# A change to a kernel

A Trainium2 kernel in raw Bass. Each change is traced through the code before it is run; then its result is given, and at the end why.

## The inputs

From the reference program:

~~~python
kernel_name = 'mk_decoder_preln_d1_seqx_r4_14de15'
~~~

The reference program's inputs, by name, type and shape:

~~~text
x: float32 [16, 256, 256]
ctx_1024: float32 [16, 256, 256]
L0_attn_wq_w: float32 [256, 256]
L0_attn_wq_b: float32 [256]
L0_attn_wk_w: float32 [256, 256]
L0_attn_wk_b: float32 [256]
L0_attn_wv_w: float32 [256, 256]
L0_attn_wv_b: float32 [256]
L0_attn_wo_w: float32 [256, 256]
L0_attn_wo_b: float32 [256]
L0_attn_wqi_w: float32 [256, 64]
L0_attn_wqi_b: float32 [64]
L0_attn_wki_w: float32 [256, 64]
L0_attn_wki_b: float32 [64]
L0_ffn_Wg: float32 [256, 8]
L0_ffn_A: float32 [8, 256, 16]
L0_ffn_B: float32 [8, 16, 256]
~~~

## The kernel

This version passes the check below. Parts that the changes do not touch are left out, as marked.

~~~python
from contextlib import ExitStack
import concourse.bass as bass
from concourse import mybir
F32 = mybir.dt.float32
BF16 = mybir.dt.bfloat16
U32 = mybir.dt.uint32
ALU = mybir.AluOpType
ACT = mybir.ActivationFunctionType
AX = mybir.AxisListType
BATCH, SEQ, DIM = 16, 256, 256
HEADS, DH = 16, 16
IDX, TOPK, ASSOC = 64, 64, 128
EXPERTS, RANK = 8, 16
P = 128
TT = SEQ // P
HALVES = DIM // P
UNITS = HEADS // 2
GROUPS = HEADS // 4
PARTS = 3
PROD = 6 * DH
MROW = PROD
CROW = PROD + PARTS
ROWS = {1: CROW, 2: CROW + 4 * PARTS}
WIDTH = {1: 512, 2: 384}
NEG = -1.0e30
EPS = 1e-5
SCALE = DH ** -0.5
Q_RUNS = ((0, 3, 0), (3, 2, 0), (5, 1, 0))
K_RUNS = ((0, 1, 0), (1, 1, 0), (2, 1, 0), (3, 1, 1), (4, 1, 1), (5, 1, 2))
RUNS = {"q1": Q_RUNS, "q2": Q_RUNS, "k1": K_RUNS, "k2": K_RUNS}
def schedule():
    A = [[[], [], []] for _ in range(UNITS)]
    B = [[[], [], []] for _ in range(UNITS)]
    A[0][0] += [("load_x", 1), ("misc_carry", None)]
    A[0][2] += [("values", 2, 3, -4)]
    A[1][0] += [("m_turn", 1, 1, -1), ("stack_read", "k2", -2)]
    A[1][1] += [("o_turn", 2, 0, -4)]
    A[1][2] += [("ln_stats", 1, 1), ("ctx_values", -2)]
    A[2][0] += [("m_load", 1, 1, -1)]
    A[2][1] += [("o_turn", 2, 1, -4)]
    A[2][2] += [("values", 1, 0, -1), ("ln_apply", 1, 1), ("x_residual", -4)]
    A[3][0] += [("q2_turn", -2), ("load_ctx", -1)]
    A[3][2] += [("m_split", 2, 0, -3), ("ln_stats", 3, -4), ("split_low", "q2", -2)]
    A[4][0] += [("xn_turn", 1, 1)]
    A[4][2] += [("values", 1, 1, -1), ("ln_apply", 3, -4), ("x_bias", 0)]
    A[5][0] += [("m_turn", 2, 0, -3), ("stack_write", "q2", -2)]
    A[5][1] += [("project", "q1", 1)]
    A[6][0] += [("m_load", 2, 0, -3), ("stack_read", "q2", -2)]
    A[6][1] += [("xn_turn", 3, -4)]
    A[6][2] += [("values", 1, 2, -1), ("split_low", "q1", 1)]
    A[7][0] += [("project", "k1", 1), ("hold", -3)]
    A[7][1] += [("experts_in", -4)]
    A[7][2] += [("m_split", 2, 1, -3), ("gate", -4)]
    B[0][0] += [("stack_write", "q1", 1)]
    B[0][1] += [("mask_turn", 0)]
    B[0][2] += [("values", 1, 3, -1), ("gate_weights", -4), ("split_low", "k1", 1)]
    B[1][0] += [("m_turn", 2, 1, -3)]
    B[1][1] += [("idx_project", 1)]
    B[1][2] += [("rotate_k", -1)]
    B[2][0] += [("m_load", 2, 1, -3), ("stack_read", "q1", 1), ("o_turn", 1, 0, -1)]
    B[2][1] += [("o_turn", 1, 1, -1)]
    B[2][2] += [("values", 2, 0, -3)]
    B[3][0] += [("stack_write", "k1", 1), ("idx_scores", 1)]
    B[3][1] += [("h_turn", -4)]
    B[3][2] += [("m_split", 1, 0, 0)]
    B[4][0] += [("o_features", -1)]
    B[4][1] += [("k2_turn", -1)]
    B[4][2] += [("values", 2, 1, -3), ("split_low", "k2", -1)]
    B[5][0] += [("out_proj", -1)]
    B[5][1] += [("m_turn", 1, 0, 0), ("stack_read", "k1", 1)]
    B[5][2] += [("ln_stats", 2, -1)]
    B[6][0] += [("m_load", 1, 0, 0), ("experts_out", -4), ("stack_write", "k2", -1)]
    B[6][1] += [("project_v", 1)]
    B[6][2] += [("values", 2, 2, -3)]
    B[7][2] += [("m_split", 1, 1, 0), ("ln_apply", 2, -1), ("rotate_q", -1)]
    for r, (slots, u, lag) in enumerate([(B, 3, 1), (B, 7, 1)] + [(A, u, 0) for u in range(6)]):
        slots[u][2].insert(0, ("topk", r, lag))
    steps = []
# ... lines 79 to 81 left out
    for u in range(UNITS):
        steps += B[u][0] + [("scores", 2, u, -3)] + B[u][1] + [("maxima", 1, u, 0)] + B[u][2]
    return steps
SCHEDULE = schedule()
USES_MISC = ("m_turn", "xn_turn", "project", "project_v", "idx_project", "idx_scores", "mask_turn", "o_turn",
             "o_features", "out_proj", "k2_turn", "q2_turn", "experts_in", "h_turn", "experts_out")
BANK = {s[:-1]: i % 2 for i, s in enumerate(s for s in SCHEDULE if s[0] in USES_MISC)}
LAGS = [s[-1] for s in SCHEDULE if s[-1] is not None]
FIRST = -max(LAGS)
LAST = BATCH - 1 - min(LAGS)
LOOP = 1 - min(LAGS)
TRIPS = (BATCH - max(LAGS) - LOOP) // 2
def decoder_layer(nc, x, ctx_in_dram, wq, wk, wv, wo, wi, bqk, bv, bo, bi, wgh, wb, rope_q, rope_k,
                  count_q, count_k, out):
    with ExitStack() as stack:
        def sb(name, shape, dt=F32):
            return stack.enter_context(nc.sbuf_tensor(name, shape, dt))
        def ps(name, shape, dt=F32):
            return stack.enter_context(nc.psum_tensor(name, shape, dt))
        def sem(name):
            return stack.enter_context(nc.semaphore(name))
        wq_sb, wk_sb, wv_sb, wo_sb = (sb(n, [P, HALVES, DIM]) for n in ("wq_sb", "wk_sb", "wv_sb", "wo_sb"))
        wi_sb = sb("wi_sb", [P, HALVES, 2 * IDX])
        wgh_sb = sb("wgh_sb", [P, HALVES, EXPERTS * RANK + EXPERTS])
        wb_sb = sb("wb_sb", [P, DIM])
        bqk_sb = sb("bqk_sb", [P, 4])
        bi_sb = sb("bi_sb", [IDX, 2])
        bv_sb, bo_sb = sb("bv_sb", [P, DIM]), sb("bo_sb", [P, DIM])
        rq_sb, rk_sb = sb("rq_sb", [P, 2, TT, DIM]), sb("rk_sb", [P, 2, TT, DIM])
        ident, ident_b = sb("ident", [P, P]), sb("ident_b", [P, P], BF16)
        causal_kq, causal_qk = sb("causal_kq", [P, 2, P], BF16), sb("causal_qk", [P, 2, P], BF16)
        eps_t, mhalf, one_t = (sb(n, [P, TT]) for n in ("eps_t", "mhalf", "one_t"))
        held_back = sb("held_back", [P, 1])
        eid = sb("eid", [P, EXPERTS])
        stk = {t: [sb(f"{t}_stack{i}", [P, HEADS, SEQ], BF16) for i in range(2)] for t in RUNS}
        parts = {t: sb(f"{t}_parts", [P, HALVES, PARTS, SEQ], BF16) for t in RUNS}
        rest = {t: sb(f"{t}_rest", [P, HALVES, SEQ]) for t in RUNS}
        vals = {a: [sb(f"vals{a}_{i}", [P, TT, HEADS, 32]) for i in range(2)] for a in (1, 2)}
# ... lines 120 to 130 left out
        rotated = {t: sb(f"rotated_{t}", [P, TT, DIM]) for t in ("q2", "k2")}
# ... lines 132 to 152 left out
        cw = sb("cw", [P, TT, EXPERTS])
        hid = sb("hid", [P, TT, EXPERTS * RANK])
        hidw, hT = sb("hidw", [P, TT, EXPERTS * RANK]), sb("hT", [P, SEQ])
        st = [ps(f"st{i}", [P, 512]) for i in range(3)]
        mx = [ps(f"mx{i}", [P, 512]) for i in range(2)]
        pv = ps("pv", [P, 2, SEQ])
        misc_banks = [ps(f"misc{i}", [P, 512]) for i in range(2)]
        scr = {t: nc.dram_tensor(f"scr_{t}", [HALVES, PARTS, P, SEQ], BF16).ap() for t in RUNS}
        m_scr = {a: [nc.dram_tensor(f"m_scr{a}_{g}", [PARTS * 8, SEQ], BF16).ap() for g in range(2)] for a in (1, 2)}
        loaded = sem("loaded")
        zeroed, consts = sem("zeroed"), sem("consts")
        x_loaded, ctx_loaded = sem("x_loaded"), sem("ctx_loaded")
        sp_ready = sem("sp_ready")
        xb_done = sem("xb_done")
        ln_bn = sem("ln_bn")
        ln_mv = {i: sem(f"ln_mv{i}") for i in (1, 2, 3)}
        ln_rstd = {i: sem(f"ln_rstd{i}") for i in (1, 2, 3)}
        ln_done = {i: sem(f"ln_done{i}") for i in (1, 2, 3)}
        turned = {i: sem(f"turned{i}") for i in (1, 3)}
# ... lines 172 to 200 left out
        x2_done = sem("x2_done")
        ra_done = {t: sem(f"ra_done_{t}") for t in ("q2", "k2")}
        rb_done = {t: sem(f"rb_done_{t}") for t in ("q2", "k2")}
        rot_done = {t: sem(f"rot_done_{t}") for t in ("q2", "k2")}
        gh_raw, gh_done = sem("gh_raw"), sem("gh_done")
        g_max = sem("g_max")
        g_step, g_exp = sem("g_step"), sem("g_exp")
        ht_raw, ht_done = sem("ht_raw"), sem("ht_done")
        fo_raw, y_done, stored = sem("fo_raw"), sem("y_done"), sem("stored")
        G_STEPS = 9
        def count(per, b, k):
            return min(b * per + k, BATCH * per) if isinstance(b, int) else b * per + k
        def some(per, b, k):
            return not isinstance(b, int) or b * per + k > 0
        def iterate(eng, handlers):
            def iteration(n, parity):
                for name, *args, lag in SCHEDULE:
                    if name not in handlers:
                        continue
                    if lag is None:
                        handlers[name](n)
                        continue
                    b = n + lag
                    if not (isinstance(b, int) and not 0 <= b < BATCH):
                        handlers[name](b, (parity + lag) % 2, *args)
            for n in range(FIRST, LOOP):
                iteration(n, n % 2)
            with eng.Fori(LOOP, LOOP + 2 * TRIPS - 1, 2) as n:
                iteration(n, LOOP % 2)
                iteration(n + 1, (LOOP + 1) % 2)
            for n in range(LOOP + 2 * TRIPS, LAST + 1):
                iteration(n, n % 2)
        def misc_of(*step):
            return misc_banks[BANK[step]]
        def st_of(a, h):
            return st[(h + 1) % 3 if a == 1 else h % 3]
        tok = "(t p) d -> p t d"
        LOADS = [(wq_sb, wq.rearrange("(f p) n -> p f n", p=P)), (wk_sb, wk.rearrange("(f p) n -> p f n", p=P)),
                 (wv_sb, wv.rearrange("(f p) n -> p f n", p=P)), (wo_sb, wo.rearrange("(f p) n -> p f n", p=P)),
                 (wi_sb, wi.rearrange("(f p) n -> p f n", p=P)), (wgh_sb, wgh.rearrange("(f p) n -> p f n", p=P)),
                 (wb_sb, wb), (rq_sb, rope_q.rearrange("c (t p) d -> p c t d", p=P)),
                 (rk_sb, rope_k.rearrange("c (t p) d -> p c t d", p=P)),
                 (bqk_sb, bqk), (bi_sb, bi)]
        LOADS += [(bv_sb, bv.partition_broadcast(P)), (bo_sb, bo.partition_broadcast(P))]
        for i in range(2):
            LOADS += [(stk["q2"][i][CROW:ROWS[2]], count_q), (stk["k2"][i][MROW:ROWS[2]], count_k),
                      (stk["k1"][i][MROW:CROW], count_k[0:PARTS])]
        block = stack.enter_context(nc.Block())
        @block.sync
        def _(sp):
            for n, (dst, src) in enumerate(LOADS):
                sp.dma_start(dst if isinstance(dst, bass.AP) else dst[:], src).then_inc(loaded, 16)
            def load_x(b, par):
                if some(1, b - 2, 1):
                    sp.wait_ge(xb_done, count(1, b - 2, 1))
                sp.sem_inc(sp_ready, 1)
                if some(1, b - 1, 1):
                    sp.wait_ge(ln_done[1], count(1, b - 1, 1))
                sp.sem_inc(sp_ready, 1)
                sp.dma_start(x_in[par][:], x[b].rearrange(tok, p=P)).then_inc(x_loaded, 16)
            def load_ctx(b, par):
                if some(1, b - 1, 1):
                    sp.wait_ge(rot_done["k2"], count(1, b - 1, 1))
                if some(1, b - 1, 1):
                    sp.wait_ge(v_done[2], count(1, b - 1, 1))
                sp.sem_inc(sp_ready, 1)
                sp.dma_start(ctx_t[:], ctx_in_dram[b].rearrange(tok, p=P)).then_inc(ctx_loaded, 16)
            def stack_write(b, par, t):
                if some(16 * len(RUNS[t]), b, 0):
                    sp.wait_ge(stk_done[t], count(16 * len(RUNS[t]), b, 0))
                sp.wait_ge(low_done[t], count(2, b, 2))
                for f in range(HALVES):
                    sp.dma_start(scr[t][f].rearrange("r p s -> p r s"), parts[t][:, f]).then_inc(scr_done[t], 16)
            def stack_read(b, par, t):
                a = int(t[1])
                if some(UNITS, b - 1, 0):
                    sp.wait_ge(st_ready[a], count(HEADS, b - 1, 0))
                sp.wait_ge(scr_done[t], count(16 * HALVES, b, 16 * HALVES))
                rows = scr[t].rearrange("f r (d g) s -> f (r d) (g s)", d=DH)
                for blk, n, part in RUNS[t]:
                    dst = stk[t][par][blk * DH:(blk + n) * DH].rearrange("p (f g) s -> p f (g s)", f=HALVES)
                    sp.dma_start(dst, rows[:, part * DH:(part + n) * DH].rearrange("f r s -> r f s"))\
                      .then_inc(stk_done[t], 16)
            def m_turn(b, par, a, g):
                sp.wait_ge(m_out[a], count(2, b, g + 1))
                sp.dma_start(m_scr[a][g], m_rows[a][g][:]).then_inc(m_written[a][g], 16)
            def m_load(b, par, a, g):
                sp.wait_ge(m_written[a][g], count(16, b, 16))
                sp.dma_start(stk[f"q{a}"][par][MROW:MROW + PARTS, 8 * g:8 * g + 8, :],
                             m_scr[a][g].rearrange("(r h) s -> r h s", r=PARTS)).then_inc(m_done[a][g], 16)
            def hold(b, par):
                if some(2, b - 1, 0):
                    sp.wait_ge(x2_done, count(1, b - 1, 0))
                sp.wait_ge(x1_done, count(1, b, 1))
                sp.dma_start(x1_held[par][:], x1[par][:]).then_inc(held, 16)
            def experts_out(b, par):
                sp.wait_ge(y_done, count(1, b, 1))
                sp.sem_inc(sp_ready, 1)
                sp.dma_start(out[b].rearrange(tok, p=P), y[:]).then_inc(stored, 16)
            iterate(sp, dict(load_x=load_x, load_ctx=load_ctx, stack_write=stack_write, stack_read=stack_read,
                             m_turn=m_turn, m_load=m_load, hold=hold, experts_out=experts_out))
            sp.wait_ge(stored, 16 * BATCH)
            for t in RUNS:
                sp.wait_ge(scr_done[t], 16 * HALVES * BATCH)
            for a in (1, 2):
                for g in range(2):
                    sp.wait_ge(m_written[a][g], 16 * BATCH)
        @block.gpsimd
        def _(pool):
            for a in (1, 2):
                for v in vals[a]:
                    pool.memset(v[:], 1.0)
            pool.memset(eps_t[:], EPS)
            pool.memset(mhalf[:], -0.5)
            pool.memset(one_t[:], 1.0)
            for t in (ident, ident_b, causal_kq, causal_qk):
                pool.memset(t[:], 0.0).then_inc(zeroed, 1)
            for e in range(EXPERTS):
                pool.memset(eid[:, e:e + 1], float(e))
            pool.wait_ge(zeroed, 4)
            for t in (ident, ident_b):
                pool.affine_select(out=t[:], in_=t[:], compare_op=ALU.not_equal, fill=1.0, base=0,
                                   pattern=[[-1, P]], channel_multiplier=1)
            pool.affine_select(out=causal_kq[:], in_=causal_kq[:], compare_op=ALU.is_ge, fill=NEG, base=0,
                               pattern=[[0, 2], [1, P]], channel_multiplier=-1)
            pool.affine_select(out=causal_qk[:], in_=causal_qk[:], compare_op=ALU.is_ge, fill=NEG, base=0,
                               pattern=[[0, 2], [-1, P]], channel_multiplier=1).then_inc(consts, 1)
            pool.wait_ge(loaded, 16 * len(LOADS))
            def ln_stats(b, par, i):
                if some(1, b, 0):
                    pool.wait_ge(ln_done[i], count(1, b, 0))
                pool.wait_ge(ln_mv[i], count(1, b, 1))
                pool.tensor_tensor(var_eps[i][:], mv[i][:, :, 1], eps_t[:], ALU.add).then_inc(ln_rstd[i], 1)
                pool.wait_ge(ln_rstd[i], count(2, b, 1))
                pool.tensor_tensor(rstd[i][:], var_eps[i][:], mhalf[:], ALU.pow).then_inc(ln_rstd[i], 1)
            def x_bias(b, par):
                if some(1, b - 2, 1):
                    pool.wait_ge(x1_done, count(1, b - 2, 1))
                pool.wait_ge(x_loaded, count(16, b, 16))
                pool.tensor_tensor(xb[par][:], x_in[par][:], bo_sb[:].unsqueeze(1).broadcast_to([P, TT, DIM]),
                                   ALU.add).then_inc(xb_done, 1)
            def split_low(b, par, t):
                if some(16 * HALVES, b, 0):
                    pool.wait_ge(scr_done[t], count(16 * HALVES, b, 0))
                pool.wait_ge(rest_done[t], count(1, b, 1))
                pool.tensor_tensor(parts[t][:, :, 1, :], rest[t][:],
                                   one_t[:].unsqueeze(2).broadcast_to([P, HALVES, SEQ]), ALU.mult).then_inc(low_done[t], 1)
                pool.wait_ge(low_done[t], count(2, b, 1))
                pool.tensor_tensor(parts[t][:, :, 2, :], rest[t][:], parts[t][:, :, 1, :], ALU.subtract)\
                    .then_inc(low_done[t], 1)
            def m_split(b, par, a, g):
                src, dst = neg_max[a][:, :, 8 * g:8 * g + 8], m_parts[a][g]
                one = one_t[:].unsqueeze(2).broadcast_to([P, TT, 8])
                if some(2, b - 1, g + 1):
                    pool.wait_ge(m_raw[a], count(2, b - 1, g + 1))
                pool.wait_ge(mx_done[a], count(HEADS, b, 8 * g + 8))
                pool.tensor_tensor(dst[:, :, 0:8], src, one, ALU.mult).then_inc(m_step[a], 1)
                pool.wait_ge(m_step[a], count(8, b, 4 * g + 1))
                pool.tensor_tensor(m_rest[a][:], src, dst[:, :, 0:8], ALU.subtract).then_inc(m_step[a], 1)
                pool.wait_ge(m_step[a], count(8, b, 4 * g + 2))
                pool.tensor_tensor(dst[:, :, 8:16], m_rest[a][:], one, ALU.mult).then_inc(m_step[a], 1)
                pool.wait_ge(m_step[a], count(8, b, 4 * g + 3))
                pool.tensor_tensor(dst[:, :, 16:24], m_rest[a][:], dst[:, :, 8:16], ALU.subtract)\
                    .then_inc(m_step[a], 1)
            def x_residual(b, par):
                pool.wait_ge(held, count(16, b, 16))
                if some(1, b - 1, 1):
                    pool.wait_ge(y_done, count(1, b - 1, 1))
                pool.wait_ge(o_done[2], count(2, b, 2))
                pool.tensor_tensor(x2[:], x1_held[par][:], o[2][:], ALU.add).then_inc(x2_done, 1)
            def swapped(t, src, table):
                s = src[:].rearrange("p t (i e) -> p t i e", e=2)
                d = rot_b[t][:].rearrange("p t (i e) -> p t i e", e=2)
                w = table[:, 1].rearrange("p t (i e) -> p t i e", e=2)
                pool.tensor_tensor(d[:, :, :, 0], s[:, :, :, 1], w[:, :, :, 0], ALU.mult)
                pool.tensor_tensor(d[:, :, :, 1], s[:, :, :, 0], w[:, :, :, 1], ALU.mult).then_inc(rb_done[t], 1)
            def rotation_sum(t):
                lie = "p t (f g d) -> p (t f) g d"
                pool.tensor_tensor(rotated[t][:].rearrange("p t (f d g) -> p (t f) g d", f=HALVES, d=DH),
                                   rot_a[t][:].rearrange(lie, f=HALVES, d=DH),
                                   rot_b[t][:].rearrange(lie, f=HALVES, d=DH), ALU.add).then_inc(rot_done[t], 1)
            def rotate_k(b, par):
                pool.wait_ge(ctx_loaded, count(16, b, 16))
                pool.tensor_tensor(rot_a["k2"][:], ctx_t[:], rk_sb[:, 0], ALU.mult).then_inc(ra_done["k2"], 1)
                swapped("k2", ctx_t, rk_sb)
                if some(1, b, 0):
                    pool.wait_ge(raw_ready["k2"], count(1, b, 0))
                pool.wait_ge(ra_done["k2"], count(1, b, 1))
                pool.wait_ge(rb_done["k2"], count(1, b, 1))
                rotation_sum("k2")
            def rotate_q(b, par):
                pool.wait_ge(ln_done[2], count(1, b, 1))
                pool.tensor_tensor(rot_a["q2"][:], xn[2][:], rq_sb[:, 0], ALU.mult).then_inc(ra_done["q2"], 1)
                swapped("q2", xn[2], rq_sb)
                if some(1, b, 0):
                    pool.wait_ge(raw_ready["q2"], count(1, b, 0))
                pool.wait_ge(ra_done["q2"], count(1, b, 1))
                pool.wait_ge(rb_done["q2"], count(1, b, 1))
                rotation_sum("q2")
            iterate(pool, dict(ln_stats=ln_stats, x_bias=x_bias, m_split=m_split, x_residual=x_residual, split_low=split_low, rotate_k=rotate_k,
                               rotate_q=rotate_q))
        @block.scalar
        def _(act):
            act.wait_ge(loaded, 16 * len(LOADS))
            act.wait_ge(consts, 1)
            def scores(b, par, a, u):
                if u >= 4:
                    act.wait_ge(pv_ready[a], count(GROUPS, b, u // 2 - 1))
                elif a == 1:
                    if some(GROUPS, b - 2, u // 2 - 1):
                        act.wait_ge(pv_ready[2], count(GROUPS, b - 2, u // 2 - 1))
                elif some(GROUPS, b + 3, u // 2 - 1):
                    act.wait_ge(pv_ready[1], count(GROUPS, b + 3, u // 2 - 1))
                for h in range(2 * u, 2 * u + 2):
                    act.wait_ge(st_ready[a], count(HEADS, b, h + 1))
                    act.activation(expo[u % 4][:, h % 2, 0:WIDTH[a]], st_of(a, h)[:, 0:WIDTH[a]], ACT.Exp, scale=SCALE)\
                       .then_inc(exp_done[a], 1)
            def values(b, par, a, g):
                act.wait_ge(pv_ready[a], count(GROUPS, b, g + 1))
                act.activation(oT[a][:, g, :], pv[:, g % 2, :], ACT.Copy).then_inc(pv_done[a], 1)
            def m_turn(b, par, a, g):
                misc = misc_of("m_turn", a, g)
                if some(16, b, 0):
                    act.wait_ge(m_written[a][g], count(16, b, 0))
                act.wait_ge(m_raw[a], count(2, b, g + 1))
                act.activation(m_rows[a][g][:], misc[0:PARTS * 8, 0:P].bitcast(BF16), ACT.Copy).then_inc(m_out[a], 1)
            def xn_turn(b, par, i):
                misc = misc_of("xn_turn", i)
                act.wait_ge(turned[i], count(1, b, 1))
                act.activation(xnT[i][:].rearrange("p f s -> p (f s)"), misc[:], ACT.Copy).then_inc(turned_out[i], 1)
            def high(b, t):
                misc = misc_of("project", t) if t[1] == "1" else misc_of(t + "_turn")
                if some(16 * HALVES, b, 0):
                    act.wait_ge(scr_done[t], count(16 * HALVES, b, 0))
                act.wait_ge(raw_ready[t], count(1, b, 1))
                for f in range(HALVES):
                    src = misc[:, f * SEQ:(f + 1) * SEQ]
                    if t[1] == "1":
                        c = f + (2 if t == "k1" else 0)
                        i = act.activation(parts[t][:, f, 0, :], src, ACT.Identity, bias=bqk_sb[:, c:c + 1])
                    else:
                        i = act.activation(parts[t][:, f, 0, :], src, ACT.Copy)
                i.then_inc(high_done[t], 1)
            def idx_project(b, par):
                misc = misc_of("idx_project")
                act.wait_ge(ip_raw, count(1, b, 1))
                act.activation(idxT[:, 0:SEQ], misc[0:IDX, 0:SEQ], ACT.Identity, bias=bi_sb[:, 0:1])
                act.activation(idxT[:, SEQ:SEQ + ASSOC], misc[0:IDX, SEQ:SEQ + ASSOC], ACT.Identity,
                               bias=bi_sb[:, 1:2]).then_inc(ip_done, 1)
            def idx_scores(b, par):
                misc = misc_of("idx_scores")
                if some(1, b, 0):
                    act.wait_ge(mask_done, count(1, b, 0))
                act.wait_ge(is_raw, count(1, b, 1))
                act.activation(work[:].rearrange("p t k -> p (t k)"), misc[:, 0:TT * ASSOC], ACT.Relu)\
                   .then_inc(is_done, 1)
            def mask_turn(b, par):
                misc = misc_of("mask_turn")
                act.wait_ge(maskT_raw, count(1, b, 1))
                act.activation(maskT[:], misc[:, 0:P].bitcast(BF16), ACT.Copy).then_inc(maskT_done, 1)
            def o_features(b, par):
                misc = misc_of("o_features")
                act.wait_ge(of_raw, count(1, b, 1))
                act.activation(o1T[:].rearrange("p f s -> p (f s)"), misc[:], ACT.Copy).then_inc(of_done, 1)
            def ctx_values(b, par):
                if some(GROUPS, b - 1, 0):
                    act.wait_ge(pv_ready[2], count(GROUPS, b - 1, 0))
                act.wait_ge(ctx_loaded, count(16, b, 16))
                for t in range(TT):
                    i = act.activation(vals[2][par][:, t, :, 0:DH], ctx_t[:, t, :].rearrange("p (h d) -> p h d", d=DH),
                                       ACT.Copy)
                i.then_inc(v_done[2], 1)
            def gate(b, par):
                act.wait_ge(g_step, count(G_STEPS, b, 2))
                act.activation(gexp[:], gap[:], ACT.Exp).then_inc(g_exp, 1)
            def experts_in(b, par):
                misc = misc_of("experts_in")
                if some(G_STEPS, b, 0):
                    act.wait_ge(g_step, count(G_STEPS, b, 0))
                act.wait_ge(gh_raw, count(1, b, 1))
                src = misc[:, 0:TT * 136].rearrange("p (t c) -> p t c", t=TT)
                act.activation(hid[:], src[:, :, 0:P], ACT.Copy)
                act.activation(logits[:], src[:, :, P:P + EXPERTS], ACT.Copy).then_inc(gh_done, 1)
            def h_turn(b, par):
                misc = misc_of("h_turn")
                act.wait_ge(ht_raw, count(1, b, 1))
                act.activation(hT[:], misc[:, 0:SEQ], ACT.Copy).then_inc(ht_done, 1)
            iterate(act, dict(scores=scores, values=values, m_turn=m_turn, xn_turn=xn_turn,
                              project=lambda b, par, t: high(b, t), k2_turn=lambda b, par: high(b, "k2"),
                              q2_turn=lambda b, par: high(b, "q2"), idx_project=idx_project, idx_scores=idx_scores,
                              mask_turn=mask_turn, o_features=o_features, ctx_values=ctx_values, gate=gate,
                              experts_in=experts_in, h_turn=h_turn))
        @block.vector
        def _(dve):
            dve.wait_ge(loaded, 16 * len(LOADS))
            dve.wait_ge(consts, 1)
            LN_IN = {1: lambda par: x_in[par], 2: lambda par: x1[par], 3: lambda par: x2}
            def maxima(b, par, a, u):
                for h in range(2 * u, 2 * u + 2):
                    dve.wait_ge(mx_ready[a], count(HEADS, b, h + 1))
                    src = mx[h % 2]
                    if a == 1:
                        i = dve.tensor_reduce(neg_max[a][:, :, h], src[:].rearrange("p (t k) -> p t k", t=TT), AX.X,
                                              ALU.max, negate=True)
                    else:
                        dve.tensor_reduce(neg_max[a][:, 0, h:h + 1], src[:, 0:P], AX.X, ALU.max, negate=True)
                        i = dve.tensor_reduce(neg_max[a][:, 1, h:h + 1], src[:, P:3 * P], AX.X, ALU.max, negate=True)
                    i.then_inc(mx_done[a], 1)
            def topk(b, par, r):
# ... lines 510 to 519 left out
                if r == 7:
# ... lines 521 to 526 left out
                    dve.tensor_scalar(mask[:], work[:], 0.0, NEG, ALU.is_ge, ALU.mult).then_inc(mask_done, 1)
            def ln_stats(b, par, i):
                src = LN_IN[i](par)
                if i == 1:
                    dve.wait_ge(x_loaded, count(16, b, 16))
                if i == 2:
                    dve.wait_ge(x1_done, count(1, b, 1))
                if i == 3:
                    dve.wait_ge(x2_done, count(1, b, 1))
                if some(2, b, 0):
                    dve.wait_ge(ln_rstd[i], count(2, b, 0))
                for t in range(TT):
                    ins = dve.bn_stats(stats[i][:, t, :], src[:, t, :])
                ins.then_inc(ln_bn, 1)
                dve.wait_ge(ln_bn, 1)
                dve.sem_clear(ln_bn)
                for t in range(TT):
                    ins = dve.bn_aggr(mv[i][:, t, :], stats[i][:, t, :])
                ins.then_inc(ln_mv[i], 1)
            def ln_apply(b, par, i):
                src = LN_IN[i](par)
                if i in turned:
                    if some(1, b, 0):
                        dve.wait_ge(turned[i], count(1, b, 0))
                else:
                    if some(1, b, 0):
                        dve.wait_ge(rot_done["q2"], count(1, b, 0))
                dve.wait_ge(ln_mv[i], count(1, b, 1))
                dve.wait_ge(ln_rstd[i], count(2, b, 2))
                for t in range(TT):
                    ins = dve.tensor_scalar(xn[i][:, t, :], src[:, t, :], mv[i][:, t, 0:1], rstd[i][:, t:t + 1],
                                            ALU.subtract, ALU.mult)
                ins.then_inc(ln_done[i], 1)
            def split_rest(b, t):
                misc = misc_of("project", t) if t[1] == "1" else misc_of(t + "_turn")
                if some(2, b, 0):
                    dve.wait_ge(low_done[t], count(2, b, 0))
                dve.wait_ge(raw_ready[t], count(1, b, 1))
                dve.wait_ge(high_done[t], count(1, b, 1))
                if t[1] == "1":
                    for f in range(HALVES):
                        c = f + (2 if t == "k1" else 0)
                        i = dve.scalar_tensor_tensor(out=rest[t][:, f, :], in0=misc[:, f * SEQ:(f + 1) * SEQ],
                                                     scalar=bqk_sb[:, c:c + 1], in1=parts[t][:, f, 0, :],
                                                     op0=ALU.add, op1=ALU.subtract)
                else:
                    i = dve.tensor_tensor(rest[t][:], misc[:].rearrange("p (f s) -> p f s", f=HALVES),
                                          parts[t][:, :, 0, :], ALU.subtract)
                i.then_inc(rest_done[t], 1)
            def project_v(b, par):
                misc = misc_of("project_v")
                if some(GROUPS, b - 1, 0):
                    dve.wait_ge(pv_ready[1], count(GROUPS, b - 1, 0))
                dve.wait_ge(v_raw, count(1, b, 1))
                for t in range(TT):
                    i = dve.tensor_tensor(vals[1][par][:, t, :, 0:DH],
                                          misc[:, t * DIM:(t + 1) * DIM].rearrange("p (h d) -> p h d", d=DH),
                                          bv_sb[:].rearrange("p (h d) -> p h d", d=DH), ALU.add)
                i.then_inc(v_done[1], 1)
            def o_turn(b, par, a, t):
# ... lines 587 to 589 left out
                if a == 2 and some(1, b, 0):
                    dve.wait_ge(x2_done, count(1, b, 0))
                dve.reciprocal(rsum[a][:, t, :], src[:, :, DH]).then_inc(o_rcp[a], 1)
                dve.wait_ge(o_rcp[a], count(2, b, t + 1))
                dst = o[a][:, t, :].rearrange("p (h d) -> p h d", d=DH)
                dve.tensor_tensor(dst, src[:, :, 0:DH], rsum[a][:, t, :].unsqueeze(2).broadcast_to([P, HEADS, DH]),
                                  ALU.mult).then_inc(o_done[a], 1)
            def out_proj(b, par):
                misc = misc_of("out_proj")
                if some(16, b - 1, 0):
                    dve.wait_ge(held, count(16, b - 1, 0))
                dve.wait_ge(xb_done, count(1, b, 1))
                dve.wait_ge(wo_raw, count(1, b, 1))
                dve.tensor_tensor(x1[par][:], misc[:].rearrange("p (t d) -> p t d", t=TT), xb[par][:], ALU.add)\
                   .then_inc(x1_done, 1)
            def gate(b, par):
                dve.wait_ge(gh_done, count(1, b, 1))
                dve.memset(held_back[:], 0.0)
# ... lines 608 to 640 left out
                i.then_inc(g_step, 1)
            def experts_out(b, par):
                misc = misc_of("experts_out")
                if some(16, b, 0):
                    dve.wait_ge(stored, count(16, b, 0))
                dve.wait_ge(fo_raw, count(1, b, 1))
                dve.tensor_tensor(y[:], misc[:].rearrange("p (t d) -> p t d", t=TT), x2[:], ALU.add)\
                   .then_inc(y_done, 1)
            iterate(dve, dict(maxima=maxima, topk=topk, ln_stats=ln_stats, ln_apply=ln_apply,
                              project=lambda b, par, t: split_rest(b, t),
                              k2_turn=lambda b, par: split_rest(b, "k2"), q2_turn=lambda b, par: split_rest(b, "q2"),
                              project_v=project_v, o_turn=o_turn, out_proj=out_proj, gate=gate,
                              gate_weights=gate_weights, experts_out=experts_out))
        @block.tensor
        def _(pe):
            pe.wait_ge(loaded, 16 * len(LOADS))
            pe.wait_ge(consts, 1)
            taken = {}
            def misc_carry(n):
                if not isinstance(n, int) or n == LOOP + 2 * TRIPS:
                    taken[misc_of("project_v").name] = (v_done[1], count(1, n, 1))
                    taken[misc_of("experts_out").name] = (y_done, count(1, n - 5, 1))
            def two_diagonals(tile):
                return tile[:].rearrange("p (t c) -> p t c", t=2)[:, :, 0:P]
            def scores(b, par, a, u):
                if u == 0 and a == 1:
                    pe.wait_ge(maskT_done, count(1, b, 1))
                if u == 0 and some(HEADS, b, 0):
                    pe.wait_ge(exp_done[a], count(HEADS, b, 0))
                if u % 4 == 0:
                    pe.wait_ge(m_done[a][u // 4], count(16, b, 16))
                q, k, rows = stk[f"q{a}"][par], stk[f"k{a}"][par], ROWS[a]
                for h in range(2 * u, 2 * u + 2):
                    dst = st_of(a, h)
                    if h >= 3:
                        pe.wait_ge(exp_done[a], count(HEADS, b, h - 2))
                    elif a == 1 and some(HEADS, b - 3, 14 + h):
                        pe.wait_ge(exp_done[2], count(HEADS, b - 3, 14 + h))
                    elif a == 2:
                        pe.wait_ge(exp_done[1], count(HEADS, b + 2, (15, 16, 14)[h]))
                    pe.matmul(dst[:, 0:SEQ], k[0:rows, h, 0:P], q[0:rows, h, :], start=True, stop=False)
                    if a == 1:
                        pe.matmul(dst[:, 0:SEQ], ident_b[:], maskT[:], start=False, stop=True)
                        i = pe.matmul(dst[:, SEQ:2 * SEQ], k[0:rows, h, P:SEQ], q[0:rows, h, :],
                                      start=True, stop=True)
                    else:
                        pe.matmul(dst[:, SEQ:SEQ + P], k[0:rows, h, P:SEQ], q[0:rows, h, P:SEQ],
                                  start=False, stop=False)
                        i = pe.matmul(two_diagonals(dst), ident_b[:], causal_kq[:], start=False, stop=True)
                    i.then_inc(st_ready[a], 1)
            def maxima(b, par, a, u):
                if u == 0:
                    for t in (f"q{a}", f"k{a}"):
                        pe.wait_ge(stk_done[t], count(16 * len(RUNS[t]), b, 16 * len(RUNS[t])))
                    if a == 1:
                        pe.wait_ge(mask_done, count(1, b, 1))
                    if some(HEADS, b, 0):
                        pe.wait_ge(mx_done[a], count(HEADS, b, 0))
                q, k = stk[f"q{a}"][par], stk[f"k{a}"][par]
                for h in range(2 * u, 2 * u + 2):
                    dst = mx[h % 2]
                    if h >= 2:
                        pe.wait_ge(mx_done[a], count(HEADS, b, h - 1))
                    elif a == 2:
                        pe.wait_ge(mx_done[1], count(HEADS, b + 2, 15 + h))
                    elif some(HEADS, b - 3, 15 + h):
                        pe.wait_ge(mx_done[2], count(HEADS, b - 3, 15 + h))
                    if a == 1:
                        for t in range(TT):
                            pe.matmul(dst[:, t * SEQ:(t + 1) * SEQ], q[0:PROD, h, t * P:(t + 1) * P],
                                      k[0:PROD, h, :], start=(t == 0), stop=False)
                        i = pe.matmul(two_diagonals(dst), ident_b[:], mask[:], start=False, stop=True)
                    else:
                        pe.matmul(dst[:, 0:P], q[0:PROD, h, 0:P], k[0:PROD, h, 0:P], start=True, stop=False)
                        pe.matmul(dst[:, P:3 * P], q[0:PROD, h, P:SEQ], k[0:PROD, h, :], start=False, stop=False)
                        i = pe.matmul(two_diagonals(dst), ident_b[:], causal_qk[:], start=False, stop=True)
                    i.then_inc(mx_ready[a], 1)
            def values(b, par, a, g):
                if g == 0:
                    pe.wait_ge(v_done[a], count(1, b, 1))
# ... lines 721 to 735 left out
            def m_turn(b, par, a, g):
                misc = misc_of("m_turn", a, g)
                if misc.name in taken:
                    pe.wait_ge(*taken[misc.name])
                pe.wait_ge(m_step[a], count(8, b, 4 * g + 4))
                for t in range(TT):
                    i = pe.transpose(misc[:, 0:P].bitcast(BF16)[0:PARTS * 8, t * P:(t + 1) * P], m_parts[a][g][:, t, :], ident_b[:])
                i.then_inc(m_raw[a], 1)
                taken[misc.name] = (m_out[a], count(2, b, g + 1))
            def turn(misc, src):
                for f in range(HALVES):
                    for t in range(TT):
                        i = pe.transpose(misc[:, f * SEQ + t * P:f * SEQ + (t + 1) * P],
                                         src[:, t, f * P:(f + 1) * P], ident[:])
                return i
            def xn_turn(b, par, i):
                misc = misc_of("xn_turn", i)
                if misc.name in taken:
                    pe.wait_ge(*taken[misc.name])
                pe.wait_ge(ln_done[i], count(1, b, 1))
                turn(misc, xn[i]).then_inc(turned[i], 1)
                taken[misc.name] = (turned_out[i], count(1, b, 1))
            def project(b, par, t):
                misc = misc_of("project", t)
                w = wq_sb if t == "q1" else wk_sb
                if misc.name in taken:
                    pe.wait_ge(*taken[misc.name])
                pe.wait_ge(turned_out[1], count(1, b, 1))
                for f in range(HALVES):
                    for c in range(HALVES):
                        i = pe.matmul(misc[:, f * SEQ:(f + 1) * SEQ], w[:, c, f * P:(f + 1) * P], xnT[1][:, c, :],
                                      start=(c == 0), stop=(c == 1))
                i.then_inc(raw_ready[t], 1)
                taken[misc.name] = (rest_done[t], count(1, b, 1))
            def project_v(b, par):
                misc = misc_of("project_v")
                if misc.name in taken:
                    pe.wait_ge(*taken[misc.name])
                for t in range(TT):
                    for c in range(HALVES):
                        i = pe.matmul(misc[:, t * DIM:(t + 1) * DIM], xnT[1][:, c, t * P:(t + 1) * P], wv_sb[:, c, :],
                                      start=(c == 0), stop=(c == 1))
                i.then_inc(v_raw, 1)
                taken[misc.name] = (v_done[1], count(1, b, 1))
# ... lines 780 to 799 left out
            def mask_turn(b, par):
                misc = misc_of("mask_turn")
                if misc.name in taken:
                    pe.wait_ge(*taken[misc.name])
                pe.wait_ge(mask_done, count(1, b, 1))
                for t in range(TT):
                    i = pe.transpose(misc[:, 0:P].bitcast(BF16)[:, t * P:(t + 1) * P], mask[:, t, :], ident_b[:])
                i.then_inc(maskT_raw, 1)
                taken[misc.name] = (maskT_done, count(1, b, 1))
            def o_turn(b, par, a, t):
                misc = misc_of("o_turn", a, t)
                if misc.name in taken:
                    pe.wait_ge(*taken[misc.name])
                pe.wait_ge(pv_done[a], count(GROUPS, b, GROUPS))
                for g in range(GROUPS):
                    i = pe.transpose(misc[:, g * P:(g + 1) * P], oT[a][:, g, t * P:(t + 1) * P], ident[:])
                i.then_inc(o_raw[a], 1)
                taken[misc.name] = (o_done[a], count(2, b, t + 1))
            def o_features(b, par):
                misc = misc_of("o_features")
                if misc.name in taken:
                    pe.wait_ge(*taken[misc.name])
                pe.wait_ge(o_done[1], count(2, b, 2))
                turn(misc, o[1]).then_inc(of_raw, 1)
                taken[misc.name] = (of_done, count(1, b, 1))
# ... lines 825 to 835 left out
            def rotated_turn(b, t):
                misc = misc_of(t + "_turn")
                if misc.name in taken:
                    pe.wait_ge(*taken[misc.name])
                pe.wait_ge(rot_done[t], count(1, b, 1))
                turn(misc, rotated[t]).then_inc(raw_ready[t], 1)
                taken[misc.name] = (rest_done[t], count(1, b, 1))
# ... lines 843 to 878 left out
_CONSTS = ("rope_q", "rope_k", "count_q", "count_k")
_INS = ["x", "ctx", "wq", "wk", "wv", "wo", "wi", "bqk", "bv", "bo", "bi", "wgh", "wb", *_CONSTS]
def constants():
# ... lines 882 to 890 left out
    for s in (scale, f(1.0) / scale):
        cos, sin = np.cos(angle) * s, np.sin(angle) * s
        c = np.tile(np.repeat(cos, 2, axis=1), (1, HEADS))
        signed = np.tile(np.stack([-sin, sin], axis=-1).reshape(SEQ, DH), (1, HEADS))
        tables.append(np.stack([c, signed]).astype(f))
    b16 = np.dtype("bfloat16")
    count_q = np.zeros((4, PARTS, HEADS, SEQ), b16)
# ... lines 898 to 907 left out
    count_k = np.ones((PARTS + 4 * PARTS, HEADS, SEQ), b16)
# ... lines 909 to 911 left out
def kernel(**inputs):
# ... lines 913 to 920 left out
        wo=g[a + "wo_w"], wi=np.concatenate([g[a + "wqi_w"], g[a + "wki_w"]], axis=1),
        bqk=np.concatenate([g[a + "wq_b"][order], g[a + "wk_b"][order]]).reshape(4, P).T, bv=g[a + "wv_b"], bo=g[a + "wo_b"],
        bi=np.stack([g[a + "wqi_b"], g[a + "wki_b"]], axis=1),
        wgh=np.concatenate([g[f + "A"].transpose(1, 0, 2).reshape(DIM, EXPERTS * RANK), g[f + "Wg"]], axis=1),
        wb=g[f + "B"].reshape(EXPERTS * RANK, DIM), **dict(zip(_CONSTS, constants())))
    arrays = {k: np.ascontiguousarray(v) for k, v in arrays.items()}
    nc = bacc.Bacc("TRN2", target_bir_lowering=False, num_devices=1)
    args = [nc.dram_tensor(f"in_{n}", arrays[n].shape, mybir.dt.from_np(arrays[n].dtype), kind="ExternalInput").ap()
            for n in _INS]
    args.append(nc.dram_tensor("out_0", (BATCH, SEQ, DIM), F32, kind="ExternalOutput").ap())
# ... lines 931 to 934 left out
~~~

## The check

Each version is built for the chip and then run in the instruction-level simulator with its race detector on. The run must end, and the outputs must be finite and agree with the reference within bounds. A version can fail by a data race, a semaphore race, a deadlock, NaN or inf, wrong values, a read of memory that it has not written, or a refusal by the build. The simulator fills memory that was never written with NaN and refuses most reads of bytes that still belong to an earlier tile.

## Change 1, to the kernel above

~~~diff
--- before.py
+++ after.py
@@ -40,17 +40,18 @@
     A[2][1] += [("o_turn", 2, 1, -4)]
     A[2][2] += [("values", 1, 0, -1), ("ln_apply", 1, 1), ("x_residual", -4)]
     A[3][0] += [("q2_turn", -2), ("load_ctx", -1)]
-    A[3][2] += [("m_split", 2, 0, -3), ("ln_stats", 3, -4), ("split_low", "q2", -2)]
-    A[4][0] += [("xn_turn", 1, 1)]
+    A[3][2] += [("m_split", 2, 0, -3), ("ln_stats", 3, -4), ("split_rest", "q2", -2), ("split_low", "q2", -2)]
+    A[4][1] += [("xn_turn", 1, 1)]
     A[4][2] += [("values", 1, 1, -1), ("ln_apply", 3, -4), ("x_bias", 0)]
     A[5][0] += [("m_turn", 2, 0, -3), ("stack_write", "q2", -2)]
     A[5][1] += [("project", "q1", 1)]
     A[6][0] += [("m_load", 2, 0, -3), ("stack_read", "q2", -2)]
     A[6][1] += [("xn_turn", 3, -4)]
+    A[5][2] += [("split_rest", "q1", 1)]
     A[6][2] += [("values", 1, 2, -1), ("split_low", "q1", 1)]
     A[7][0] += [("project", "k1", 1), ("hold", -3)]
     A[7][1] += [("experts_in", -4)]
-    A[7][2] += [("m_split", 2, 1, -3), ("gate", -4)]
+    A[7][2] += [("m_split", 2, 1, -3), ("split_rest", "k1", 1), ("gate", -4)]
     B[0][0] += [("stack_write", "q1", 1)]
     B[0][1] += [("mask_turn", 0)]
     B[0][2] += [("values", 1, 3, -1), ("gate_weights", -4), ("split_low", "k1", 1)]
@@ -65,7 +66,7 @@
     B[3][2] += [("m_split", 1, 0, 0)]
     B[4][0] += [("o_features", -1)]
     B[4][1] += [("k2_turn", -1)]
-    B[4][2] += [("values", 2, 1, -3), ("split_low", "k2", -1)]
+    B[4][2] += [("values", 2, 1, -3), ("split_rest", "k2", -1), ("split_low", "k2", -1)]
     B[5][0] += [("out_proj", -1)]
     B[5][1] += [("m_turn", 1, 0, 0), ("stack_read", "k1", 1)]
     B[5][2] += [("ln_stats", 2, -1)]
@@ -159,7 +160,7 @@
         misc_banks = [ps(f"misc{i}", [P, 512]) for i in range(2)]
         scr = {t: nc.dram_tensor(f"scr_{t}", [HALVES, PARTS, P, SEQ], BF16).ap() for t in RUNS}
         m_scr = {a: [nc.dram_tensor(f"m_scr{a}_{g}", [PARTS * 8, SEQ], BF16).ap() for g in range(2)] for a in (1, 2)}
-        loaded = sem("loaded")
+        loaded_early, loaded_late = sem("loaded_early"), sem("loaded_late")
         zeroed, consts = sem("zeroed"), sem("consts")
         x_loaded, ctx_loaded = sem("x_loaded"), sem("ctx_loaded")
         sp_ready = sem("sp_ready")
@@ -212,6 +213,8 @@
             return min(b * per + k, BATCH * per) if isinstance(b, int) else b * per + k
         def some(per, b, k):
             return not isinstance(b, int) or b * per + k > 0
+        def first(b):
+            return isinstance(b, int) and b == 0
         def iterate(eng, handlers):
             def iteration(n, parity):
                 for name, *args, lag in SCHEDULE:
@@ -235,21 +238,20 @@
         def st_of(a, h):
             return st[(h + 1) % 3 if a == 1 else h % 3]
         tok = "(t p) d -> p t d"
-        LOADS = [(wq_sb, wq.rearrange("(f p) n -> p f n", p=P)), (wk_sb, wk.rearrange("(f p) n -> p f n", p=P)),
-                 (wv_sb, wv.rearrange("(f p) n -> p f n", p=P)), (wo_sb, wo.rearrange("(f p) n -> p f n", p=P)),
-                 (wi_sb, wi.rearrange("(f p) n -> p f n", p=P)), (wgh_sb, wgh.rearrange("(f p) n -> p f n", p=P)),
-                 (wb_sb, wb), (rq_sb, rope_q.rearrange("c (t p) d -> p c t d", p=P)),
-                 (rk_sb, rope_k.rearrange("c (t p) d -> p c t d", p=P)),
-                 (bqk_sb, bqk), (bi_sb, bi)]
-        LOADS += [(bv_sb, bv.partition_broadcast(P)), (bo_sb, bo.partition_broadcast(P))]
+        by_half = "(f p) n -> p f n"
+        EARLY = [(wq_sb[:], wq.rearrange(by_half, p=P)), (bqk_sb[:], bqk), (wk_sb[:], wk.rearrange(by_half, p=P)),
+                 (wi_sb[:], wi.rearrange(by_half, p=P)), (bi_sb[:], bi), (wv_sb[:], wv.rearrange(by_half, p=P)),
+                 (bv_sb[:], bv.partition_broadcast(P))]
+        LATE = [(stk["k1"][i][MROW:CROW], count_k[0:PARTS]) for i in range(2)]
+        LATE += [(bo_sb[:], bo.partition_broadcast(P)), (wo_sb[:], wo.rearrange(by_half, p=P)),
+                 (rk_sb[:], rope_k.rearrange("c (t p) d -> p c t d", p=P)),
+                 (rq_sb[:], rope_q.rearrange("c (t p) d -> p c t d", p=P)),
+                 (wgh_sb[:], wgh.rearrange(by_half, p=P)), (wb_sb[:], wb)]
         for i in range(2):
-            LOADS += [(stk["q2"][i][CROW:ROWS[2]], count_q), (stk["k2"][i][MROW:ROWS[2]], count_k),
-                      (stk["k1"][i][MROW:CROW], count_k[0:PARTS])]
+            LATE += [(stk["q2"][i][CROW:ROWS[2]], count_q), (stk["k2"][i][MROW:ROWS[2]], count_k)]
         block = stack.enter_context(nc.Block())
         @block.sync
         def _(sp):
-            for n, (dst, src) in enumerate(LOADS):
-                sp.dma_start(dst if isinstance(dst, bass.AP) else dst[:], src).then_inc(loaded, 16)
             def load_x(b, par):
                 if some(1, b - 2, 1):
                     sp.wait_ge(xb_done, count(1, b - 2, 1))
@@ -258,6 +260,11 @@
                     sp.wait_ge(ln_done[1], count(1, b - 1, 1))
                 sp.sem_inc(sp_ready, 1)
                 sp.dma_start(x_in[par][:], x[b].rearrange(tok, p=P)).then_inc(x_loaded, 16)
+                if first(b):
+                    for dst, src in EARLY:
+                        sp.dma_start(dst, src).then_inc(loaded_early, 16)
+                    for dst, src in LATE:
+                        sp.dma_start(dst, src).then_inc(loaded_late, 16)
             def load_ctx(b, par):
                 if some(1, b - 1, 1):
                     sp.wait_ge(rot_done["k2"], count(1, b - 1, 1))
@@ -307,14 +314,11 @@
                     sp.wait_ge(m_written[a][g], 16 * BATCH)
         @block.gpsimd
         def _(pool):
-            for a in (1, 2):
-                for v in vals[a]:
-                    pool.memset(v[:], 1.0)
+            for t in (ident, ident_b, causal_kq, causal_qk):
+                pool.memset(t[:], 0.0).then_inc(zeroed, 1)
             pool.memset(eps_t[:], EPS)
             pool.memset(mhalf[:], -0.5)
             pool.memset(one_t[:], 1.0)
-            for t in (ident, ident_b, causal_kq, causal_qk):
-                pool.memset(t[:], 0.0).then_inc(zeroed, 1)
             for e in range(EXPERTS):
                 pool.memset(eid[:, e:e + 1], float(e))
             pool.wait_ge(zeroed, 4)
@@ -325,7 +329,10 @@
                                pattern=[[0, 2], [1, P]], channel_multiplier=-1)
             pool.affine_select(out=causal_qk[:], in_=causal_qk[:], compare_op=ALU.is_ge, fill=NEG, base=0,
                                pattern=[[0, 2], [-1, P]], channel_multiplier=1).then_inc(consts, 1)
-            pool.wait_ge(loaded, 16 * len(LOADS))
+            for v in (*vals[1], *vals[2]):
+                ins = pool.memset(v[:], 1.0)
+            ins.then_inc(consts, 1)
+            pool.wait_ge(consts, 2)
             def ln_stats(b, par, i):
                 if some(1, b, 0):
                     pool.wait_ge(ln_done[i], count(1, b, 0))
@@ -336,6 +343,8 @@
             def x_bias(b, par):
                 if some(1, b - 2, 1):
                     pool.wait_ge(x1_done, count(1, b - 2, 1))
+                if first(b):
+                    pool.wait_ge(loaded_late, 16 * len(LATE))
                 pool.wait_ge(x_loaded, count(16, b, 16))
                 pool.tensor_tensor(xb[par][:], x_in[par][:], bo_sb[:].unsqueeze(1).broadcast_to([P, TT, DIM]),
                                    ALU.add).then_inc(xb_done, 1)
@@ -401,8 +410,7 @@
                                rotate_q=rotate_q))
         @block.scalar
         def _(act):
-            act.wait_ge(loaded, 16 * len(LOADS))
-            act.wait_ge(consts, 1)
+            act.wait_ge(consts, 2)
             def scores(b, par, a, u):
                 if u >= 4:
                     act.wait_ge(pv_ready[a], count(GROUPS, b, u // 2 - 1))
@@ -432,6 +440,8 @@
                 misc = misc_of("project", t) if t[1] == "1" else misc_of(t + "_turn")
                 if some(16 * HALVES, b, 0):
                     act.wait_ge(scr_done[t], count(16 * HALVES, b, 0))
+                if first(b) and t == "q1":
+                    act.wait_ge(loaded_early, 16 * len(EARLY))
                 act.wait_ge(raw_ready[t], count(1, b, 1))
                 for f in range(HALVES):
                     src = misc[:, f * SEQ:(f + 1) * SEQ]
@@ -492,8 +502,6 @@
                               experts_in=experts_in, h_turn=h_turn))
         @block.vector
         def _(dve):
-            dve.wait_ge(loaded, 16 * len(LOADS))
-            dve.wait_ge(consts, 1)
             LN_IN = {1: lambda par: x_in[par], 2: lambda par: x1[par], 3: lambda par: x2}
             def maxima(b, par, a, u):
                 for h in range(2 * u, 2 * u + 2):
@@ -557,10 +565,13 @@
                     ins = dve.tensor_scalar(xn[i][:, t, :], src[:, t, :], mv[i][:, t, 0:1], rstd[i][:, t:t + 1],
                                             ALU.subtract, ALU.mult)
                 ins.then_inc(ln_done[i], 1)
-            def split_rest(b, t):
+            def split_rest(b, par, t):
                 misc = misc_of("project", t) if t[1] == "1" else misc_of(t + "_turn")
                 if some(2, b, 0):
                     dve.wait_ge(low_done[t], count(2, b, 0))
+                if first(b) and t == "q1":
+                    dve.wait_ge(loaded_early, 16 * len(EARLY))
+                    dve.wait_ge(consts, 2)
                 dve.wait_ge(raw_ready[t], count(1, b, 1))
                 dve.wait_ge(high_done[t], count(1, b, 1))
                 if t[1] == "1":
@@ -647,13 +658,11 @@
                 dve.tensor_tensor(y[:], misc[:].rearrange("p (t d) -> p t d", t=TT), x2[:], ALU.add)\
                    .then_inc(y_done, 1)
             iterate(dve, dict(maxima=maxima, topk=topk, ln_stats=ln_stats, ln_apply=ln_apply,
-                              project=lambda b, par, t: split_rest(b, t),
-                              k2_turn=lambda b, par: split_rest(b, "k2"), q2_turn=lambda b, par: split_rest(b, "q2"),
+                              split_rest=split_rest,
                               project_v=project_v, o_turn=o_turn, out_proj=out_proj, gate=gate,
                               gate_weights=gate_weights, experts_out=experts_out))
         @block.tensor
         def _(pe):
-            pe.wait_ge(loaded, 16 * len(LOADS))
             pe.wait_ge(consts, 1)
             taken = {}
             def misc_carry(n):
@@ -689,6 +698,8 @@
                         i = pe.matmul(two_diagonals(dst), ident_b[:], causal_kq[:], start=False, stop=True)
                     i.then_inc(st_ready[a], 1)
             def maxima(b, par, a, u):
+                if first(b) and a == 1 and u == 0:
+                    pe.wait_ge(loaded_late, 16 * len(LATE))
                 if u == 0:
                     for t in (f"q{a}", f"k{a}"):
                         pe.wait_ge(stk_done[t], count(16 * len(RUNS[t]), b, 16 * len(RUNS[t])))
@@ -760,6 +771,8 @@
                 w = wq_sb if t == "q1" else wk_sb
                 if misc.name in taken:
                     pe.wait_ge(*taken[misc.name])
+                if first(b) and t == "q1":
+                    pe.wait_ge(loaded_early, 16 * len(EARLY))
                 pe.wait_ge(turned_out[1], count(1, b, 1))
                 for f in range(HALVES):
                     for c in range(HALVES):
~~~

### Trace

1. The hunks, in order.
 - Schedule A: new steps `("split_rest","q2",-2)` in A[3][2], `("split_rest","q1",1)` in A[5][2], `("split_rest","k1",1)` in A[7][2]. `("xn_turn",1,1)` goes from A[4][0] to A[4][1].
 - Schedule B: `("split_rest","k2",-1)` in B[4][2].
 - Semaphores: `loaded` becomes `loaded_early` and `loaded_late`.
 - `first(b)`: true only for the integer 0.
 - `LOADS` becomes `EARLY` and `LATE`.
 - SP: the loads move behind the first x DMA in `load_x`.
 - Pool: memsets reordered; the `vals` memsets come after the masks and raise `consts` to 2; the wait on `loaded` becomes `consts` 2. `x_bias` gains a `loaded_late` wait.
 - ACT: start wait is `consts` 2; `high` gains a `loaded_early` wait for q1.
 - DVE: both start waits go; `split_rest` takes `par` and gains first-trip waits; handlers renamed.
 - PE: start wait on `loaded` goes; `maxima` gains `loaded_late`, `project` gains `loaded_early`.

2. Load counts. EARLY holds wq, bqk, wk, wi, bi, wv, bv: 7, so the wait is for 112. LATE holds 2 k1 rows, bo, wo, rk, rq, wgh, wb, and 2 × 2 stack rows: 12, so 192. The old list was 11 + 2 + 6 = 19 = 7 + 12, so no tensor is lost. Each wait asks for the full total of its semaphore, as the Trainium skill demands in its DMA page, since partial counts say nothing about which bytes landed.

3. When are they issued? The greatest lag is 1 and the least printed lag is -4, so FIRST = -1 and LOOP = 5. At n = -1, `load_x` gets b = 0 and `first(0)` is true. Its `some` guards are false (-2+1 and -1+1 are not above 0), so SP issues x and then 19 loads without waiting. In the `Fori` b is no int and `first` is false. No later trip raises these semaphores again.

4. EARLY readers. PE reads wq in `project` q1 at A[5][1], n = -1, after `pe.wait_ge(loaded_early, 16 * len(EARLY))`. wk at A[7], wi at B[1], wv at B[6] follow on the same PE stream. ACT reads bqk in `high`, after its own wait; bi at B[1][1] comes later. DVE reads bqk in `split_rest` q1 after its wait; bv in `project_v` at B[6] follows. Does anything read these before A[5] of n = -1? PE has `xn_turn` only, with `ident`; ACT copies; DVE does `ln_stats` and `ln_apply` from x_in. No.

5. LATE readers. Pool reads bo in `x_bias` b = 0 (A[4][2], n = 0) after `pool.wait_ge(loaded_late, ...)`; rk and rq at lag -1 first run at n = 1. PE waits in `maxima` a = 1, u = 0, b = 0, which is B[0] at n = 0. wo (lag -1), wgh and wb (lag -4) come at n = 1 and after. The `stk` constant rows are read by `scores`; `scores` 1 for b = 0 needs `maxT`-style rows m_rows derived from `maxima` 1 of b = 0, and `m_load` 1,1 has lag -1, so it runs at n = 1; `scores` 2 has lag -3. The lines that place the A half are left out, but `m_done[1]` makes the `scores` wait depend on `maxima` 1 anyway. `scores` 2 sits at n = 3.

6. Correction to wording in step 5: the rows concerned are `m_rows`, reached via `neg_max` and `m_split`; no other name exists. The order claimed is unaffected.

7. Do LATE DMAs collide with other writes to `stk`? k1 rows MROW:CROW = 96:99; q2 rows 99:111; k2 rows 96:111. `stack_read` writes rows 0:96 (6 blocks of 16). `m_load` writes rows 96:99 of q1 and q2. Disjoint.

8. Pool constants. Four memsets of ident and masks raise `zeroed` to 4, waited on before `affine_select`. eps_t, mhalf, one_t and eid are written before the selects. The causal_qk select raises `consts` to 1, and the last of four `vals` memsets raises it to 2; both come from Pool in queue order. Could a wait for 1 be met by the second increment instead? ScalarE/VectorE/GpSimdE queues are strict FIFO per the Trainium skill's PSUM page, but it also warns that Pool cores are not barriered against each other; an instruction completes only when all eight cores are done, and each core takes them in order, so the memset's increment cannot precede the select's. Then `consts` ≥ 1 means the selects are complete.
 `pool.wait_ge(consts, 2)` precedes `ln_stats`, so eps_t and mhalf are finished although DVE's `ln_mv` no longer implies `consts`.

9. `vals` users. ACT `ctx_values` overwrites columns 0:DH of `vals[2]` after its start wait for 2. DVE `project_v` writes `vals[1]` first at n = -1, B[6][1]; DVE waited for `consts` 2 at A[5][2] of the same n. PE reads the ones column after `v_done`, raised by these engines after that wait. The memset is therefore ordered ahead through both chains.

10. DVE without start waits. Before A[5][2] at n = -1 it runs `ln_stats` 1 (waits `x_loaded`) and `ln_apply` 1 (waits `ln_mv`, `ln_rstd`). `topk` first runs at B[3] with lag 1, and `gate`, which may read eid, has lag -4. The bodies of both are partly left out, but they lie after the `consts` wait.

11. Misc banks. `split_rest` is not in `USES_MISC`. A gives m_turn11 0, o20 1, o21 0, q2_turn 1, xn1 0, m20 1, q1 0, xn3 1, k1 0, experts_in 1; B starts mask_turn 0 and runs to project_v 0. Moving `xn_turn` 1 within A[4] leaves it between q2_turn and m_turn(2,0), so BANK is unchanged. `misc_of("project", t)` and `misc_of(t + "_turn")` still find their keys.

12. Does the delayed `split_rest` lose the bank or block? Successors on the same bank: q2_turn → m_turn(2,0) at A[5][0], split at A[3][2]; q1 → k1 at A[7][0], split at A[5][2]; k1 → mask_turn at B[0][1], split at A[7][2]; k2 → m_turn(1,0) at B[5][1], split at B[4][2]. PE waits `rest_done` in each case through `taken`, so the bank is not overwritten. Every split precedes its waiter in schedule order, and the DVE work newly ahead of it (the same unit's `maxima`, `topk`, `ln_stats` 3) needs only PE work issued ahead of the waiter. No cycle arises.

13. Other `split_rest` hazards. ACT and DVE both read the bank; `dve.wait_ge(high_done[t], ...)` separates them. `rest` is rewritten only after `low_done` 2b. Pool's `split_low` for q1 (A[6][2]), k1 (B[0][2]), q2 (A[3][2]) and k2 (B[4][2]) waits `rest_done`; for the last two the split stands in the same list, on another engine. ACT's next write of `parts` waits `scr_done`, which follows `low_done` and hence `rest_done`.

14. `xn_turn` at A[4][1]. It needs `ln_done[1]` from A[2][2], and `project` q1 at A[5][1] waits `turned_out[1]`. The previous xnT readers lie earlier on PE; MATMULs complete in program order, so `turned[1]` protects ACT's overwrite. PE's and ACT's `scores` of A[4] now come first; neither awaits it.

15. Handler signatures: `split_rest(b, par, t)` matches `handlers[name](b, parity, *args)`. PE and ACT have no handler of that name and skip it. No operand shape or memory changes; one semaphore is added in net.

16. Weighing. No fault found. The riskiest new access is PE's use of the late-loaded `stk` rows and weights without a start wait, closed by `pe.wait_ge(loaded_late, 16 * len(LATE))` in `maxima` at b = 0; next is `vals`, closed by `consts` 2 on ACT and DVE. The forecast is that the version passes.

Verdict before the run: it passes the check (chance of passing: 89 in 100).

### Result

The version passed the check.

## Why change 1 passed

A near version failed with a data race:

~~~text
RaceCondition: Single-core race (core 0)
READ(eps_t) without proper synchronization with prior op WRITE(eps_t) which is Pool instruction #9, but this READ is only synchronized with Pool instructions through #8.
Prior Instruction I-778 :  PL Memset out=[dt.float32@eps_t_set:[[2, 128], [1, 2]]] mode=Const constant=925353388 
Current Instruction I-807 :  PL TensorTensor wait:S[ln_mv1]>=1 out=[dt.float32@var_eps1_set:[[2, 128], [1, 2]]] in=[dt.float32@mv1_set+1:[[4, 128], [2, 2]], dt.float32@eps_t_set:[[2, 128], [1, 2]]] op=AluOpType.add  update:S[ln_rstd1]++1
~~~

From that version to this one:

~~~diff
--- before.py
+++ after.py
@@ -333,4 +333,5 @@
                 ins = pool.memset(v[:], 1.0)
             ins.then_inc(consts, 1)
+            pool.wait_ge(consts, 2)
             def ln_stats(b, par, i):
                 if some(1, b, 0):
~~~

The easiest place to break was the first read of `eps_t` on Pool. `ln_stats` waits only on semaphores that DVE or its own chain raises, then reads `eps_t` and `mhalf`, which Pool memsets wrote.

Before the change, `dve.wait_ge(consts, 1)` stood at the head of the DVE stream, so `ln_mv` implied that Pool's select, and the memsets issued ahead of it, were done. The change removes that DVE wait; the first DVE wait on `consts` is now in `split_rest` for q1, after `ln_stats` 1. It also moves the `eps_t` and `mhalf` memsets behind the four that raise `zeroed`, so Pool's own `pool.wait_ge(zeroed, 4)`, whose last increment used to come after them, no longer covers them.

The added `pool.wait_ge(consts, 2)` restores the order on Pool itself, ahead of every handler. The near version lacks only that line. Its message names the pair: Memset I-778 writes `eps_t`, TensorTensor I-807 waits only `S[ln_mv1]>=1`, and Pool is synchronized only through #8 while the write is #9. That #8 is the last zeroing memset, covered by `pool.wait_ge(zeroed, 4)`, is likely; `eps_t` is the next memset in the code.

The deciding rule comes from the message: program order on Pool does not count as synchronization for this read. The other removed waits are replaced by `loaded_early` at 112, `loaded_late` at 192 and `consts` waits ahead of the printed first uses.

The trace in hindsight. The forecast was right. Step 8 decided it: it names `pool.wait_ge(consts, 2)`, `eps_t` and `mhalf`, and notes that DVE's `ln_mv` no longer implies `consts`. Step 16 then ranked the late-loaded rows as riskiest, though the near run shows `eps_t` was one line from failing.

Step 12 is false where it says the DVE work ahead "needs only PE work issued ahead of the waiter": `ln_stats` 3 also waits `x2_done`, which Pool raises and which rests on SP's `held`. Step 5's "`maxT`-style rows" is no printed name; step 6 corrects it.

Steps 12 and 14 lean on the left-out lines that place the A half, step 10 on the partly left-out `topk` and `gate`. The pass settles those doubts for the check only; a chip was not run.

To carry over. When a start-up wait is taken off one engine, check whether another engine relied on it through a semaphore chain, including Pool reading constants that Pool itself wrote.
